# A change to a kernel

A Trainium2 kernel in raw Bass. Each change is traced through the code before it is run; then its result is given, and at the end why.

## The inputs

From the reference program:

~~~python
kernel_name = 'mk_flamingo_gated_d4_seqx_r8_5f686c'
~~~

The reference program's inputs, by name, type and shape:

~~~text
x: float32 [8, 128, 512]
ctx_4096: float32 [8, 128, 512]
mask_BxSxS2_bk0: bool [8, 128, 128]
g_xattn: float32 [4]
g_ffn: float32 [4]
L0_xattn_position_bias: float32 [32, 128, 128]
L0_xattn_ln_weight: float32 [512]
L0_xattn_w_q: float32 [4096, 512]
L0_xattn_w_k: float32 [4096, 512]
L0_xattn_w_v: float32 [4096, 512]
L0_xattn_w_out: float32 [512, 4096]
L0_ffn_W_base: float32 [512, 512]
L0_ffn_b_base: float32 [512]
L0_ffn_W_router: float32 [8, 512]
L0_ffn_A_stack: float32 [8, 16, 512]
L0_ffn_B_stack: float32 [8, 512, 16]
L1_xattn_Wq: float32 [1536, 512]
L1_xattn_Wk: float32 [384, 512]
L1_xattn_Wv: float32 [384, 512]
L1_xattn_Wo: float32 [512, 1536]
L1_ffn_W_base: float32 [512, 512]
L1_ffn_b_base: float32 [512]
L1_ffn_W_gate: float32 [8, 512]
L1_ffn_A: float32 [8, 16, 512]
L1_ffn_B: float32 [8, 512, 16]
L2_xattn_Wq: float32 [512, 512]
L2_xattn_bq: float32 [512]
L2_xattn_Wk: float32 [512, 512]
L2_xattn_bk: float32 [512]
L2_ffn_weight_q: int32 [512, 512]
L2_ffn_scale: float32 [512, 8]
L2_ffn_zp: float32 [512, 8]
L2_ffn_bias: float32 [512]
L3_xattn_Wq: float32 [512, 512]
L3_xattn_bq: float32 [512]
L3_xattn_Wk: float32 [512, 128]
L3_xattn_bk: float32 [128]
L3_xattn_Wv: float32 [512, 128]
L3_xattn_bv: float32 [128]
L3_xattn_Wo: float32 [512, 512]
L3_xattn_bo: float32 [512]
L3_ffn_w_gate: float32 [256, 512]
L3_ffn_s_wgate: float32 [256]
L3_ffn_w_up: float32 [256, 512]
L3_ffn_s_wup: float32 [256]
L3_ffn_w_down: float32 [512, 256]
L3_ffn_s_wdown: float32 [512]
L3_ffn_inv_gate: float32 [512]
L3_ffn_inv_up: float32 [512]
L3_ffn_inv_inter: float32 [256]
~~~

## The kernel

This version passes the check below. Parts that the changes do not touch are left out, as marked.

~~~python
from contextlib import ExitStack
import concourse.bass as bass
from concourse import mybir
F32 = mybir.dt.float32
F32R = mybir.dt.float32r
BF16 = mybir.dt.bfloat16
U8 = mybir.dt.uint8
U32 = mybir.dt.uint32
I32 = mybir.dt.int32
ALU = mybir.AluOpType
ACT = mybir.ActivationFunctionType
AX_X = mybir.AxisListType.X
P = 128
NB = 8
D = 512
DC = D // P
NPAIR = NB // 2
# ... lines 18 to 25 left out
G1 = H1 // KV1
# ... lines 27 to 37 left out
L0F, L1X, L1F, L2X, L2F, L3X, L3F = range(1, 8)
WHOLE = {L0F: 0, L1X: 1, L1F: 2, L3X: 3}
PARTS = {L1X: 0, L2X: 1, L2F: 2}
UNITS = 12
PASSES = ((0, 0), (0, 1), (1, 0))
def build(nc, A, out):
    with ExitStack() as ctx:
        sems = {}
        def S(name):
            if name not in sems:
                sems[name] = ctx.enter_context(nc.semaphore(name))
            return sems[name]
        def sb(stack, name, shape, dt=F32):
            return stack.enter_context(nc.sbuf_tensor(name, shape, dt))
# ... lines 52 to 96 left out
        f0base = sb(ctx_g, "f0base", [P, DC, D])
        ctx_g.close()
        xnTp = [sb(ctx_f, f"xnT_part{l}", [P, DC, PT2], F32R) for l in range(2)]
        for f in ("f0", "f1"):
            ffn[f] = dict(ra=sb(ctx_f, f + "ra", [P, DC, NE + NE * RANK]),
                          base=f0base if f == "f0" else sb(ctx_f, f + "base", [P, DC, D]), up=sb(ctx_f, f + "up", [P, D]))
        ctx_f.close()
        xh = sb(ctx_b, "xh", [P, 2, D], BF16)
        xs = sb(ctx_b, "xs", [P, 2, 2, D])
        qTs = sb(ctx_b, "qTs", [P, 2, DC, PT2])
        gu = sb(ctx_b, "gu", [P, 2, 2, I3])
        eg = sb(ctx_b, "eg", [P, 2, I3])
        sb(ctx_b, "ffn_rest", [P, 64])
        tb = {k: sb(ctx_b, "tb_" + k, [P, D]) for k in ("f0", "f1", "f2", "x3")}
        xn = sb(ctx_b, "xn", [P, 2, D])
        xnT = sb(ctx_b, "xnT", [P, DC, PT2])
        xb = sb(ctx_b, "xb", [P, 2, D])
        cTp = sb(ctx_b, "cTp", [P, DC, PT2])
        lg = sb(ctx_b, "lg", [P, 2, NE])
        m8 = sb(ctx_b, "m8", [P, 2, 8])
        i8 = sb(ctx_b, "i8", [P, 2, 8], U32)
        idxf = sb(ctx_b, "idxf", [P, 2, 2])
        e2 = sb(ctx_b, "e2", [P, 2, 1])
        tw = sb(ctx_b, "tw", [P, 2, 3])
        oh = sb(ctx_b, "oh", [P, 2, 3, NE])
        hs = sb(ctx_b, "hs", [P, 2, P])
        hsT = sb(ctx_b, "hsT", [P, 2, P])
        nm = sb(ctx_b, "nm", [P, 3, 8])
        sm = sb(ctx_b, "sm", [P, 3, 8])
        rs = sb(ctx_b, "rs", [P, 3, 8])
        ctx_1 = ExitStack()
        ctx_x = ExitStack()
        x_raw = sb(ctx_x, "x_raw", [P, NB, D])
        ctx_x.close()
        wq1 = [sb(ctx_1, f"wq1_{l}", [P, DC, H1 * HD1], F32R) for l in range(2)]
        wk1 = sb(ctx_1, "wk1", [P, DC, KV1 * HD1])
        wv1 = sb(ctx_1, "wv1", [P, DC, KV1 * HD1])
        wo1 = sb(ctx_1, "wo1", [P, NCH * KV1, D])
        ctx_x = ExitStack()
        wq1_raw = sb(ctx_x, "wq1_raw", [P, DC, H1 * HD1])
# ... lines 137 to 145 stand in the diff
        wq3 = sb(ctx_2, "wq3", [P, DC, D])
        wk3 = sb(ctx_2, "wk3", [P, DC, P])
        wv3 = sb(ctx_2, "wv3", [P, DC, P])
        wo3 = sb(ctx_2, "wo3", [P, G3, D])
        bq3 = sb(ctx_2, "bq3", [P, G3])
        bk3 = sb(ctx_2, "bk3", [P, 1])
        bv3 = sb(ctx_2, "bv3", [P, P])
        wg3 = sb(ctx_2, "wg3", [P, DC, 2 * I3])
        wd3 = sb(ctx_2, "wd3", [P, IC3, D])
        inv3 = sb(ctx_2, "inv3", [P, 2, D])
        invi = sb(ctx_2, "invi", [P, I3])
        sgu3 = sb(ctx_2, "sgu3", [P, 2, I3])
        sd3 = sb(ctx_2, "sd3", [P, D])
        ctx_p = ExitStack()
        wk2 = [sb(ctx_p, f"wk2_{l}", [P, DC, D], F32R) for l in range(2)]
        wq2 = [sb(ctx_p, f"wq2_{l}", [P, DC, D], F32R) for l in range(2)]
        bq2 = sb(ctx_p, "bq2", [P, DC])
        bk2 = sb(ctx_p, "bk2", [P, DC])
        w2q = sb(ctx_p, "w2q", [P, DC, D], I32)
        sc2 = sb(ctx_p, "sc2", [P, DC, D])
        zp2 = sb(ctx_p, "zp2", [P, DC, D])
        ctx_x = ExitStack()
        raw2 = {m: sb(ctx_x, f"w{m}2_raw", [P, DC, D]) for m in "kq"}
        ctx_x.close()
        w2 = [sb(ctx_p, f"w2_{l}", [P, DC, D], F32R) for l in range(2)]
        cTpp = [sb(ctx_p, f"cT_part{l}", [P, DC, PT2], F32R) for l in range(2)]
        ctk = sb(ctx_p, "ctk", [P, 2, D])
        q2 = sb(ctx_p, "q2", [P, DC, PT2])
        k2 = sb(ctx_p, "k2", [P, DC, PT2])
        p2 = sb(ctx_p, "p2", [P, 2, P])
        pT2 = sb(ctx_p, "pT2", [P, 2, P])
        ctx_p.close()
        ctx_p = ExitStack()
        vbd = sb(ctx_p, "vbd", [P, 2, KV3 * KV3_ROW])
        kmask = sb(ctx_p, "kmask", [P, 2, KV3 // 2])
        kbd = sb(ctx_p, "kbd", [P, 2, KV3, P])
        q3 = sb(ctx_p, "q3", [P, G3, PT2])
        p3 = sb(ctx_p, "p3", [P, 3, KV3, P])
        pT3 = sb(ctx_p, "pT3", [P, 2, KV3, P])
        y3 = sb(ctx_p, "y3", [P, 2, G3, P])
        qs = sb(ctx_p, "qs", [P, NPAIR, 2, 2, D])
        xsc = sb(ctx_p, "xsc", [P, NPAIR, 2, 2])
        am = sb(ctx_p, "am", [P, 2, 2])
        rsc = sb(ctx_p, "rsc", [P, 2, 2])
        sg = sb(ctx_p, "sg", [P, 2, I3])
        ih = sb(ctx_p, "ih", [P, 2, I3], BF16)
        it_ = sb(ctx_p, "it_", [P, 2, I3])
        iq = sb(ctx_p, "iq", [P, 2, I3])
        ami = sb(ctx_p, "ami", [P, 2])
        isc = sb(ctx_p, "isc", [P, NPAIR, 2])
        iri = sb(ctx_p, "iri", [P, 2])
        iT = sb(ctx_p, "iT", [P, 2, IC3, P])
        yd = sb(ctx_p, "yd", [P, 2, D])
        qc = p3[:].rearrange("p a h k -> p (a h k)")[:, 0:4 * D].rearrange("p (j w d) -> p j w d", j=2, w=2)
        ctx_p.close()
        ctx_2.close()
        ctx_b.close()
        x_dram = A["x"].rearrange("b s d -> s b d")
        out_dram = out.rearrange("b s d -> s b d")
        def row(ap):
            return ap.rearrange("(a n) -> a n", a=1).to_broadcast([P, ap.shape[0]])
        def pairs(eng, body):
            with eng.Fori(0, NPAIR - 1) as i:
                body(i)
            body(NPAIR - 1)
        def pairs_ahead(eng, body):
# ... lines 212 to 224 stand in the diff
            def load_w(m, n):
                if not (isinstance(n, int) and n == 0):
                    sp.wait_ge(S(f"w{m}_lo"), n)
                sp.dma_start(w_stage[m][:], A[f"w0{m}"][n]).then_inc(S(f"w{m}_ld"), 16)
            def load_bias(n, par):
                if not (isinstance(n, int) and n < 2):
                    sp.wait_ge(S("s_added"), 4 * (n - 1))
                sp.dma_start(pbias[:, par], A["pbias"][n].rearrange("h q k -> q h k")).then_inc(S(f"pb{par}_ld"), 16)
            for c in range(DC):
                sp.dma_start(c_raw[:, c, :], A["ctxT"][:, c, :]).then_inc(S(f"c{c}_loaded"), 16)
            load_w("k", 0)
            for k in range(NPAIR):
                sp.dma_start(x_res[:, 2 * k:2 * k + 2, :], x_dram[:, 2 * k:2 * k + 2, :]).then_inc(S(f"x{k}_loaded"), 16)
            load_w("v", 0)
            load_w("q", 0)
            for k, g in enumerate(("g_xattn", "g_ffn")):
                sp.dma_start(gates[:, 4 * k:4 * k + 4], row(A[g])).then_inc(S("g_loaded"), 16)
            sp.dma_start(ln_w[:], A["ln_w"]).then_inc(S("g_loaded"), 16)
            sp.dma_start(mask_raw, A["mask"].rearrange("b q k -> q b k")).then_inc(S("m_loaded"), 16)
            load_bias(0, 0)
            load_bias(1, 1)
            load_w("o", 0)
            load_w("k", 1)
            load_w("q", 1)
            def step(n, par):
                load_w("v", n)
                load_w("o", n)
                load_w("q", n + 1)
                load_w("k", n + 1)
                load_bias(n + 1, 1 - par)
            with sp.Fori(0, (NHP - 2) // 2) as it:
                step(2 * it + 1, 1)
                step(2 * it + 2, 0)
            load_w("v", NHP - 1)
            load_w("o", NHP - 1)
            sp.wait_ge(S("pj"), UNITS * (NHP - 1) + 4)
            def load_ffn(f):
                w = ffn[f]
                sp.dma_start(w["ra"][:, :, 0:NE], A[f + "r"]).then_inc(S(f + "_ld"), 16)
# ... lines 264 to 266 left out
            def load_ctx(i):
                sp.dma_start(cTp[:], A["ctxT"][:, :, bass.ds(i * PT2, PT2)]).then_inc(S("cT_ld"), 16)
            load_ffn("f0")
            for k in ("f0", "f1", "f2"):
                sp.dma_start(tb[k][:], row(A["b_" + k])).then_inc(S("tb_ld"), 16)
            load_ffn("f1")
            sp.wait_ge(S("pj"), UNITS * NHP)
            sp.dma_start(x_raw[:], x_dram).then_inc(S("x_again"), 16)
            load_ctx(0)
            sp.dma_start(tb["x3"][:], row(A["b_x3"])).then_inc(S("tb3_ld"), 16)
            sp.wait_ge(S("res"), NB)
            sp.dma_start(wq1_raw[:], A["wq1"]).then_inc(S("wq1_ld"), 16)
            for t, n in ((wk1, "wk1"), (wv1, "wv1")):
                sp.dma_start(t[:], A[n]).then_inc(S("x1_ld"), 16)
            sp.dma_start(wo1[:], A["wo1"]).then_inc(S("wo1_ld"), 16)
            def next_ctx(n, i):
                sp.wait_ge(S("cT_used"), n)
                load_ctx(i)
            with sp.Fori(1, NPAIR) as i:
                next_ctx(i, i)
            sp.wait_ge(S("res"), NB * (L1X + 1))
            next_ctx(NPAIR, 0)
            for m in "kq":
                sp.dma_start(raw2[m][:], A[f"w{m}2"]).then_inc(S(f"w{m}2_ld"), 16)
            for t, n in ((bq2, "bq2"), (bk2, "bk2")):
                sp.dma_start(t[:], A[n]).then_inc(S("x2_ld"), 16)
            sp.dma_start(ctk[:], A["ctx"][0:2].rearrange("b s d -> s b d")).then_inc(S("ctk_ld"), 16)
            sp.dma_start(w2q[:], A["w2q"]).then_inc(S("f2_ld"), 16)
            for c in range(DC):
                for h in range(2):
                    g = 2 * c + h
                    for t, n in ((sc2, "sc2"), (zp2, "zp2")):
                        sp.dma_start(t[h * NGROUP:(h + 1) * NGROUP, c, :],
                                     A[n][g:g + 1, :].to_broadcast([NGROUP, D])).then_inc(S("f2_ld"), 16)
            for t, n in ((wq3, "wq3"), (wk3, "wk3"), (wv3, "wv3"), (wo3, "wo3"), (bq3, "bq3"), (bk3, "bk3")):
                sp.dma_start(t[:], A[n]).then_inc(S("x3_ld"), 16)
            sp.dma_start(bv3[:], row(A["bv3"])).then_inc(S("x3_ld"), 16)
            sp.dma_start(wg3[:, :, 0:I3], A["wg3"]).then_inc(S("f3_ld"), 16)
            sp.dma_start(wg3[:, :, I3:], A["wu3"]).then_inc(S("f3_ld"), 16)
            sp.dma_start(wd3[:], A["wd3"]).then_inc(S("f3_ld"), 16)
# ... lines 307 to 316 stand in the diff
            with sp.Fori(0, NB) as b:
                sp.wait_ge(S("res"), NB * L3F + b + 1)
                sp.dma_start(out_dram[:, b, :], x_res[:, b, :]).then_inc(S("stored"), 16)
            sp.wait_ge(S("stored"), 16 * NB)
        @block.gpsimd
        def _(pool):
            pool.memset(neg_half[:], -0.5)
            pool.memset(ident[:], 0.0)
            pool.iota(iota8[:], pattern=[[1, NE]], base=0, channel_multiplier=0, allow_small_or_imprecise_dtypes=True)
            pool.drain()
            pool.affine_select(out=ident[:], in_=ident[:], compare_op=ALU.not_equal, fill=1.0, base=0,
                               pattern=[[-1, P]], channel_multiplier=1).then_inc(S("const_ready"), 1)
            def split(m, n):
                pool.wait_ge(S(f"w{m}_hi"), n + 1)
                pool.tensor_tensor(w_part[m][1][:], w_stage[m][:], w_part[m][0][:].bitcast(F32),
                                   ALU.subtract).then_inc(S(f"w{m}_lo"), 1)
            split("k", 0)
            pool.wait_ge(S("a_var"), 1)
            for src, dst in ((ve, rstd), (ms, rr)):
                e = pool.tensor_tensor(dst[:], src[:], neg_half[:], ALU.pow)
            e.then_inc(S("a_rstd"), 1)
            split("v", 0)
            split("q", 0)
            split("k", 1)
            split("q", 1)
            def weights(p):
                split("v", p + 1)
                split("o", p)
                split("q", p + 2)
                split("k", p + 2)
            with pool.Fori(0, NHP - 2) as p:
                weights(p)
            split("v", NHP - 1)
            split("o", NHP - 2)
            split("o", NHP - 1)
            def rsqrt(n):
                pool.wait_ge(S("var_ready"), n + 1)
                pool.tensor_tensor(rstd[:, 0:2], ve[:, 0:2], neg_half[:, 0:2], ALU.pow).then_inc(S("rstd_ready"), 1)
            def add_bias(L, i, t):
                for j in range(2):
                    pool.wait_ge(S("res"), NB * L + 2 * i + j - 1)
                    pool.tensor_tensor(xb[:, j, :], x_res[:, 2 * i + j, :], t[:], ALU.add).then_inc(S("xb_ready"), 1)
            rsqrt(0)
# ... lines 360 to 367 stand in the diff
                for c in range(c0, c1):
                    e = pool.tensor_tensor(parts[1][:, c, :], raw[:, c, :], parts[0][:, c, :].bitcast(F32), ALU.subtract)
                if c1 == DC:
                    e.then_inc(S(name + "_lo"), 1)
# ... lines 372 to 384 stand in the diff
                    context_rest(i + 1)
            pairs_ahead(pool, x2_pool)
            rest(w2, zp2, "w2")
            pool.wait_ge(S("res"), NB * (L2X + 1))
            pool.memset(kmask[:], 1.0)
            pool.memset(vbd[:], 0.0)
            pool.drain()
            pool.affine_select(out=kmask[:], in_=kmask[:], compare_op=ALU.is_ge, fill=0.0, base=0,
                               pattern=[[-HD3, 2], [-2 * HD3, KV3 // 2]], channel_multiplier=1)
            pool.drain()
            pool.affine_select(out=kmask[:], in_=kmask[:], compare_op=ALU.is_ge, fill=0.0, base=HD3 - 1,
                               pattern=[[HD3, 2], [2 * HD3, KV3 // 2]], channel_multiplier=-1).then_inc(S("kmask_ready"), 1)
            pairs_ahead(pool, ffn_pool(L2F, tb["f2"]))
            def f3_rsqrt(n):
                pool.wait_ge(S("f3_var"), n + 1)
                pool.tensor_tensor(rstd[:, 2:4], ve[:, 2:4], neg_half[:, 2:4], ALU.pow).then_inc(S("f3_rstd"), 1)
            def f3_smooth(n, j, w):
                pool.wait_ge(S("f3_xh"), 2 * n + j + 1)
                pool.tensor_tensor(xs[:, j, w, :], xh[:, j, :], inv3[:, w, :], ALU.mult).then_inc(S("f3_xs"), 1)
            pool.wait_ge(S("f3_ld"), 9 * 16)
            pool.wait_ge(S("tb_ready"), 2)
            def x3_pool(i, first, last):
                for u in range(U3):
                    pool.wait_ge(S("x3_rs"), U3 * i + u + 1)
                    pool.tensor_tensor(p3[:, u % 3, 0:4], p3[:, u % 3, 0:4],
                                       rs[:, u % 3, 0:4].unsqueeze(2).to_broadcast([P, 4, P]),
                                       ALU.mult).then_inc(S("x3_p0"), 1)
                    if u == 2:
                        add_bias(L3X, i, tb["x3"])
                    if u == 3 and not first:
                        f3_rsqrt(i - 1)
                    if u == 4 and not last:
                        rsqrt(NPAIR * (L3X - 1) + i + 1)
                    if u >= G3 and not first:
                        f3_smooth(i - 1, (u - G3) // 2, u % 2)
            x3_pool(0, True, False)
            with pool.Fori(1, NPAIR - 1) as i:
                x3_pool(i, False, False)
            x3_pool(NPAIR - 1, False, True)
            f3_rsqrt(NPAIR - 1)
# ... lines 425 to 433 left out
        def _(act):
# ... lines 435 to 521 left out
            with act.Fori(0, (NHP - 2) // 2) as it:
# ... lines 523 to 526 left out
            def store_xnT(L, i):
                for j in range(2):
                    act.wait_ge(S("tr"), NB * (L - 1) + 2 * i + j + 1)
                    src, t = bank(j).rearrange("p (c t) -> p c t", c=DC), slice(j * P, (j + 1) * P)
                    if L in WHOLE:
                        act.activation(xnT[:, :, t], src, ACT.Copy).then_inc(S("xnT_ready"), 1)
                    if L in PARTS:
# ... lines 534 to 539 left out
            def store_next(L, i, last):
                store_xnT(L + 1 if last else L, 0 if last else i + 1)
            def ffn_act(L):
                second = int(L == L1F)
                def body(i, last):
                    for j in range(2):
                        act.wait_ge(S("ffn_top"), NB * second + 2 * i + j + 1)
                        act.activation(e2[:, j, :], m8[:, j, 0:1], ACT.Exp, bias=m8[:, j, 1:2], scale=-1.0)\
                           .then_inc(S("ffn_e2"), 1)
                    for j in range(2):
                        act.wait_ge(S("ffn_hst"), NB * second + 2 * i + j + 1)
                        act.activation(hsT[:, j, :], bank(2 + j)[:, 256:256 + P], ACT.Copy).then_inc(S("ffn_hsT"), 1)
                    store_next(L, i, last)
                return body
            def x1_act(i, last):
                for c in range(NCH):
# ... lines 556 to 558 left out
                    act.activation(k1[c * BLK:(c + 1) * BLK, G1 - 1].rearrange("p b (s t) -> p b s t", s=2), src[HD1:P],
                                   ACT.Copy).then_inc(S("k1_ready"), 1)
                def queries(kv):
                    for c0, c1 in ((0, 2), (2, 3)):
# ... lines 563 to 566 left out
                        for c in range(c0, c1):
                            e = act.activation(q1[c * BLK:(c + 1) * BLK, kv % 2, G1 - 1, :], src[HD1:P, c - c0], ACT.Copy,
                                               scale=float(HD1) ** -0.5)
                        e.then_inc(S("q1_ready"), 1)
                def probs(kv, b):
                    act.wait_ge(S("x1_max"), 8 * i + 2 * kv + b + 1)
                    s = banks2[1 + b][:].rearrange("p a (h k) -> p (a h) k", h=2)
                    for h in range(G1):
                        e = act.activation(p1[:, b, h, :], s[:, h, :], ACT.Exp, bias=nm[:, b, h:h + 1],
# ... lines 576 to 620 left out
                def probs(u, h):
                    act.wait_ge(S("x3_max"), 2 * (U3 * i + u) + h + 1)
                    s = banks2[2 - u % 2][:, h, :].rearrange("p (h k) -> p h k", h=4)
                    for k in range(4):
                        n = 4 * h + k
                        e = act.activation(p3[:, u % 3, n, :], s[:, k, :], ACT.Exp, bias=nm[:, u % 3, n:n + 1],
                                           accum_out=sm[:, u % 3, n:n + 1])
                    e.then_inc(S("x3_e"), 1)
                def probsT(u):
                    for h in range(2):
                        act.wait_ge(S("x3_tp"), 2 * (U3 * i + u) + h + 1)
                        act.activation(pT3[:, u % 2, 4 * h:4 * h + 4, :], bank(h).rearrange("p (h t) -> p h t", h=4), ACT.Copy)\
                           .then_inc(S("x3_pT"), 1)
                probs(0, 0)
                probs(0, 1)
                probs(1, 0)
                for u in range(U3):
                    probsT(u)
                    if u + 1 < U3:
                        probs(u + 1, 1)
                    if u + 2 < U3:
                        probs(u + 2, 0)
                if not last:
                    store_xnT(L3X, i + 1)
            def f3_input(i):
                for j in range(2):
                    for w in range(2):
                        act.wait_ge(S("f3_tr"), 4 * i + 2 * j + w + 1)
                        act.activation(qTs[:, w, :, j * P:(j + 1) * P], bank(2 * j + w).rearrange("p (c t) -> p c t", c=DC),
                                       ACT.Copy, bias=-ROUND).then_inc(S("f3_qT"), 1)
            def f3_exp(i):
                for j in range(2):
                    act.wait_ge(S("f3_g"), 2 * i + j + 1)
                    act.activation(eg[:, j, :], gu[:, j, 0, :], ACT.Exp, scale=-1.0).then_inc(S("f3_e"), 1)
            def f3_inner(i):
                for j in range(2):
                    act.wait_ge(S("f3_itr"), 2 * i + j + 1)
                    act.activation(iT[:, j], bank(j)[:, 0:I3].rearrange("p (c t) -> p c t", c=IC3), ACT.Copy,
                                   bias=-ROUND).then_inc(S("f3_iT"), 1)
            store_xnT(L0F, 0)
# ... lines 661 to 674 stand in the diff
            act.wait_ge(S("bias_scaled"), 2)
            pairs_ahead(act, x3_act)
            f3_input(0)
            f3_exp(0)
            with act.Fori(0, NPAIR - 1) as i:
                f3_input(i + 1)
                f3_inner(i)
                f3_exp(i + 1)
            f3_inner(NPAIR - 1)
        @block.tensor
        def _(pe):
            pe.sem_inc(S("o_done"), 1)
            pe.wait_ge(S("const_ready"), 1)
            def unit(p, par, u, order):
                if not (isinstance(p, int) and p == 0 and order < 2):
                    pe.wait_ge(S("pj_out"), UNITS * p + order - 1)
                dst = bank(order % 2)
                if u < 8:
                    w, t = (wv_["q"], xT) if u < 4 else (wv_["k"], cT)
                    h, half = (u % 4) // 2, u % 2
                    n = 0
                    for c in range(DC):
                        if isinstance(p, int) and p == 0 and order == 0:
                            pe.wait_ge(S("c_lo"), c + 1)
                        for l, r in PASSES:
                            mm = pe.matmul(dst, w[l][:, c, h * P:(h + 1) * P], t[r][:, c, half * 512:(half + 1) * 512],
                                           start=n == 0, stop=n == 3 * DC - 1)
                            n += 1
                else:
                    for k in range(2):
                        b, n = 2 * (u - 8) + k, 0
                        for c in range(DC):
                            for l, r in PASSES:
                                mm = pe.matmul(dst[:, k * PT2:(k + 1) * PT2], cT[l][:, c, b * P:(b + 1) * P],
                                               wv_["v"][r][:, c, :], start=n == 0, stop=n == 3 * DC - 1)
                                n += 1
                mm.then_inc(S("pj"), 1)
            pe.wait_ge(S("wk_lo"), 1)
            for u in range(4, 8):
                unit(0, 0, u, u - 4)
# ... lines 715 to 817 left out
            with pe.Fori(0, (NHP - 2) // 2) as it:
# ... lines 819 to 822 left out
            def turn_half(L, i, j):
                pe.wait_ge(S("xn_ready"), NB * (L - 1) + 2 * i + j + 1)
# ... lines 825 to 827 left out
            def turn_xn(L, i):
                for j in range(2):
                    turn_half(L, i, j)
            def turn_next(L, i, last):
                turn_xn(L + 1 if last else L, 0 if last else i + 1)
            def wait_xnT(L, i, j):
                pe.wait_ge(S("xnT_ready"), NB * WHOLE[L] + 2 * i + j + 1)
            def wait_parts(L, i, j):
                pe.wait_ge(S("xnT_lo"), NB * PARTS[L] + 2 * i + j + 1)
# ... lines 837 to 843 left out
            def ffn_pe(L, f):
                w, second = ffn[f], int(L == L1F)
                def body(i, last):
                    for j in range(2):
                        wait_xnT(L, i, j)
                        for c in range(DC):
                            mm = pe.matmul(bank(2 + j)[:, 0:NE + P], xnT[:, c, j * P:(j + 1) * P], w["ra"][:, c, :],
                                           start=c == 0, stop=c == DC - 1)
                        mm.then_inc(S("ffn_ra"), 1)
                    for j in range(2):
                        pe.wait_ge(S("res"), NB * L + 2 * i + j - 1)
                        for c in range(DC):
                            pe.matmul(bank(4 + j), xnT[:, c, j * P:(j + 1) * P], w["base"][:, c, :],
                                      start=c == 0, stop=False)
                    for j in range(2):
                        pe.wait_ge(S("ffn_hs"), NB * second + 2 * i + j + 1)
                        pe.transpose(bank(2 + j)[:, 256:256 + P], hs[:, j, :], ident[:]).then_inc(S("ffn_hst"), 1)
                    turn_next(L, i, last)
                    for j in range(2):
                        pe.wait_ge(S("ffn_hsT"), NB * second + 2 * i + j + 1)
                        pe.matmul(bank(4 + j), hsT[:, j, :], w["up"][:], start=False, stop=True).then_inc(S("ffn_out"), 1)
                pe.wait_ge(S(f + "_ld"), 64)
                pairs_ahead(pe, body)
            def x1_pe(i, last):
                pe.wait_ge(S("cT_ld"), 16 * (i + 1))
                for n in range(NCH):
                    if n == 2:
                        pe.wait_ge(S("res"), NB * L1X)
                    for s, t in enumerate((cTp, xnT)):
                        if n == 0 and s == 1:
                            wait_xnT(L1X, i, 1)
                        for c in range(DC):
                            mm = pe.matmul(bank(2 + n)[:, s * PT2:(s + 1) * PT2], wk1[:, c, n * P:(n + 1) * P],
                                           t[:, c, :], start=c == 0, stop=c == DC - 1)
                    mm.then_inc(S("k1_mm"), 1)
                def queries(kv, c0, c1):
                    for k in range(c0, c1):
                        n = (NCH * kv + k) * P
                        mm = split_product(bank(6 + k // 2)[:, (k % 2) * PT2:(k % 2 + 1) * PT2],
                                           lambda l, c: wq1[l][:, c, n:n + P], lambda r, c: xnTp[r][:, c, :])
                        if k > 0:
# ... lines 885 to 890 stand in the diff
                        if 2 * b + s < NCH:
                            pe.wait_ge(S("k1_ready"), NCH * i + 2 * b + s + 1)
                        for c in range(DC):
                            mm = pe.matmul(bank(2 + 2 * b + s)[:, 0:KV1 * HD1], t[:, c, b * P:(b + 1) * P], wv1[:, c, :],
                                           start=c == 0, stop=c == DC - 1)
                        mm.then_inc(S("v1_mm"), 1)
                pe.drain().then_inc(S("cT_used"), 1)
                def scores(kv, b):
                    for h in range(G1):
                        mm = pe.matmul(bank(2 + 2 * b + h // 2)[:, (h % 2) * PT2:(h % 2 + 1) * PT2],
                                       q1[:, kv % 2, h, b * P:(b + 1) * P], k1[:, kv, b, :], start=True, stop=True)
                    mm.then_inc(S("x1_s"), 1)
                def turn(kv, b):
                    n = 8 * i + 2 * kv + b
                    pe.wait_ge(S("x1_p"), n + 1)
                    for s in range(2):
                        for h in range(G1):
                            mm = pe.transpose(bank(s)[:, h * P:(h + 1) * P], p1[:, b, h, s * P:(s + 1) * P], ident[:])
                        mm.then_inc(S("x1_tp"), 1)
                def attend(kv, b):
                    n = 8 * i + 2 * kv + b
                    for s in range(2):
                        pe.wait_ge(S(f"x1_pT{s}"), n + 1)
                        mm = pe.matmul(bank(2 + 2 * b)[0:HD1], v1[:, b, s, kv * HD1:(kv + 1) * HD1], pT1[:, s, :],
                                       start=s == 0, stop=s == 1)
                    mm.then_inc(S("x1_pv"), 1)
                def project(b, n0, n1):
                    for n in range(n0, n1):
                        mm = pe.matmul(bank(6 + b), at1[:, n, b * P:(b + 1) * P], wo1[:, n, :], start=n == 0,
                                       stop=n == NCH * KV1 - 1)
                    if n1 == NCH * KV1:
                        mm.then_inc(S("x1_out"), 1)
                for kv in range(KV1):
                    pe.wait_ge(S("q1_ready"), 8 * i + 2 * kv + 2)
                    for b in range(2):
                        if kv == 0:
                            pe.wait_ge(S("v1_ready"), 4 * i + 2 * b + 2)
                        else:
                            pe.wait_ge(S("x1_at"), 8 * i + 2 * kv - 1 + b)
                        scores(kv, b)
                    if kv + 1 < KV1:
                        queries(kv + 1, 0, 2)
# ... lines 933 to 938 stand in the diff
                    attend(kv, 0)
                    turn(kv, 1)
                    attend(kv, 1)
                pe.wait_ge(S("x1_at"), 8 * i + 7)
                project(0, NCH * (KV1 - 1), NCH * KV1)
                turn_next(L1X, i, last)
                pe.wait_ge(S("x1_at"), 8 * i + 8)
                project(1, 0, NCH * KV1)
            def x2_product(w, t, b0, done):
                for oc in range(DC):
                    mm = split_product(bank(b0 + oc // 2)[:, (oc % 2) * PT2:(oc % 2 + 1) * PT2],
                                       lambda l, c: w[l][:, c, oc * P:(oc + 1) * P], lambda r, c: t[r][:, c, :])
                    if oc % 2 == 1:
                        mm.then_inc(S(done), 1)
            def x2_keys(i):
                pe.wait_ge(S("cT_lo"), i + 1)
                x2_product(wk2, cTpp, 4, "k2_mm")
            def x2_pe(i, last):
                wait_parts(L2X, i, 1)
                x2_product(wq2, xnTp, 2, "q2_mm")
                pe.wait_ge(S("q2_ready"), 2 * i + 2)
                pe.wait_ge(S("k2_ready"), 4 * i + 4)
                pe.wait_ge(S("res"), NB * L2X + 2 * i)
                for j in range(2):
                    for c in range(DC):
                        mm = pe.matmul(bank(6 + j)[:, 0:P], q2[:, c, j * P:(j + 1) * P], k2[:, c, j * P:(j + 1) * P],
                                       start=c == 0, stop=c == DC - 1)
                    mm.then_inc(S("x2_s"), 1)
                turn_next(L2X, i, last)
                if not last:
                    x2_keys(i + 1)
                for j in range(2):
                    pe.wait_ge(S("x2_p"), 2 * i + j + 1)
                    pe.transpose(bank(2 + j)[:, 0:P], p2[:, j, :], ident[:]).then_inc(S("x2_tp"), 1)
                pe.wait_ge(S("ctk_ld"), 16 * (i + 1))
                for j in range(2):
                    pe.wait_ge(S("x2_pT"), 2 * i + j + 1)
                    pe.matmul(bank(6 + j), pT2[:, j, :], ctk[:, j, :], start=True, stop=True).then_inc(S("x2_out"), 1)
            def f2_pe(i, last):
                for j in range(2):
                    wait_parts(L2F, i, j)
                    pe.wait_ge(S("res"), NB * L2F + 2 * i + j - 1)
                    mm = split_product(bank(4 + j), lambda l, c: xnTp[l][:, c, j * P:(j + 1) * P], lambda r, c: w2[r][:, c, :])
                    mm.then_inc(S("f2_out"), 1)
                    turn_half(L3X if last else L2F, 0 if last else i + 1, j)
# ... lines 984 to 1038 left out
                    turn(u)
                    if u + 2 < U3:
                        scores(u + 2)
                    attend(u)
                    if u == G3 + 1:
                        x3_project(i, 0)
                if last:
                    x3_project(i, 1)
                else:
                    turn_xn(L3X, i + 1)
                    x3_keys_values(i + 1)
            def f3_turn(i):
                for j in range(2):
                    for w in range(2):
                        pe.wait_ge(S("f3_q"), 4 * i + 2 * j + w + 1)
                        for c in range(DC):
                            mm = pe.transpose(bank(2 * j + w)[:, c * P:(c + 1) * P], qc[:, j, w, c * P:(c + 1) * P], ident[:])
                        mm.then_inc(S("f3_tr"), 1)
            def f3_gate_up(i):
                if not (isinstance(i, int) and i == 0):
                    pe.wait_ge(S("f3_g"), 2 * i)
                for j in range(2):
                    for w in range(2):
                        pe.wait_ge(S("f3_qT"), 4 * i + 2 * j + w + 1)
                        for c in range(DC):
                            mm = pe.matmul(bank(4 + j)[:, w * I3:(w + 1) * I3], qTs[:, w, c, j * P:(j + 1) * P],
                                           wg3[:, c, w * I3:(w + 1) * I3], start=c == 0, stop=c == DC - 1)
                    mm.then_inc(S("f3_gu"), 1)
            def f3_down(i):
                for j in range(2):
                    pe.wait_ge(S("f3_iq"), 2 * i + j + 1)
                    for c in range(IC3):
                        mm = pe.transpose(bank(j)[:, c * P:(c + 1) * P], iq[:, j, c * P:(c + 1) * P], ident[:])
                    mm.then_inc(S("f3_itr"), 1)
                pe.wait_ge(S("f3_yd"), 2 * i + 1)
                for j in range(2):
                    pe.wait_ge(S("f3_iT"), 2 * i + j + 1)
                    for c in range(IC3):
                        mm = pe.matmul(bank(6 + j), iT[:, j, c, :], wd3[:, c, :], start=c == 0, stop=c == IC3 - 1)
                    mm.then_inc(S("f3_out"), 1)
# ... lines 1079 to 1086 stand in the diff
            pe.wait_ge(S("res"), NB * L2X)
            x2_keys(0)
            pe.wait_ge(S("wq2_lo"), 1)
            pairs_ahead(pe, x2_pe)
            pe.wait_ge(S("w2_lo"), 1)
            pairs_ahead(pe, f2_pe)
            pe.wait_ge(S("x3_ld"), 7 * 16)
            pe.wait_ge(S("res"), NB * L3X)
            x3_keys_values(0)
            x3_pe(0, True, False)
            with pe.Fori(1, NPAIR - 1) as i:
                x3_pe(i, False, False)
            x3_pe(NPAIR - 1, False, True)
            pe.wait_ge(S("f3_ld"), 9 * 16)
            pe.sem_inc(S("f3_yd"), 1)
            f3_turn(0)
            f3_gate_up(0)
            pe.wait_ge(S("res"), NB * L3F)
            with pe.Fori(0, NPAIR - 1) as i:
                f3_turn(i + 1)
                f3_gate_up(i + 1)
                f3_down(i)
            f3_down(NPAIR - 1)
        @block.vector
        def _(dve):
            dve.sem_inc(S("at_lo"), 1)
            dve.sem_inc(S("o_added"), 2)
            for c in range(DC):
                dve.wait_ge(S("c_hi"), c + 1)
                dve.tensor_tensor(cT[1][:, c, :], c_raw[:, c, :], cT[0][:, c, :].bitcast(F32),
                                  ALU.subtract).then_inc(S("c_lo"), 1)
            for b in range(NB):
                if b % 2 == 0:
                    dve.wait_ge(S(f"x{b // 2}_loaded"), 16)
                dve.bn_stats(stat[:, b, :], x_res[:, b, :])
            dve.drain()
            for b in range(NB):
                dve.bn_aggr(mv[:, b, :], stat[:, b, :])
            dve.drain()
            dve.tensor_scalar(ve[:], mv[:, :, 1], EPS, None, ALU.add)
# ... lines 1127 to 1169 left out
            def head_pair(p, par, it, hold=False, last=False):
# ... lines 1171 to 1193 left out
                def rest(g):
                    dve.wait_ge(S("at_hi"), 4 * p + g + 1)
                    at = slice((g % 2) * 512, (g % 2 + 1) * 512)
                    dve.tensor_tensor(atT[1][:, g // 2, at], bank(5), atT[0][:, g // 2, at].bitcast(F32), ALU.subtract)\
                       .then_inc(S("at_lo"), 1)
# ... lines 1199 to 1201 left out
                if last:
# ... lines 1203 to 1211 left out
                    rest(0)
# ... lines 1213 to 1218 left out
                    rest(1)
                    norm(3)
                    rest(2)
                else:
                    scores(0)
                    norm(0)
                    for g in range(1, 4):
                        scores(g)
                        norm(g)
                        rest(g - 1)
                if last:
# ... lines 1230 to 1235 left out
                    rest(3)
# ... lines 1237 to 1247 left out
                else:
                    rest(3)
# ... lines 1250 to 1252 left out
            with dve.Fori(0, (NHP - 2) // 2) as it:
# ... lines 1254 to 1258 left out
            for k, g in (("f0", 4), ("f1", 5), ("f2", 6)):
                e = dve.tensor_scalar(tb[k][:], tb[k][:], gates[:, g:g + 1], None, ALU.mult)
# ... lines 1261 to 1264 left out
            def next_apply(L, i):
                ln_apply(NPAIR * (L - 1) + i + 1, 2 * i + 2 if not isinstance(i, int) else (2 * i + 2) % NB)
            def part_lo(L, i, j):
                if L in PARTS:
                    dve.wait_ge(S("xnT_hi"), NB * PARTS[L] + 2 * i + j + 1)
# ... lines 1270 to 1272 left out
            def next_lo(L, i, last):
                for j in range(2):
                    part_lo(L + 1 if last else L, 0 if last else i + 1, j)
# ... lines 1276 to 1278 left out
            def ffn_dve(L, gate, scaling):
                second = int(L == L1F)
                def body(i, last):
# ... lines 1282 to 1312 left out
                    next_apply(L, i)
                    next_lo(L, i, last)
# ... lines 1315 to 1318 left out
                pairs_ahead(dve, body)
# ... lines 1320 to 1322 left out
            def x1_dve(i, last):
# ... lines 1324 to 1328 left out
                def row_max(kv, b):
                    dve.wait_ge(S("x1_s"), 8 * i + 2 * kv + b + 1)
                    dve.tensor_reduce(nm[:, b, 0:G1], banks2[1 + b][:].rearrange("p a (h k) -> p (a h) k", h=2), AX_X, ALU.max,
                                      negate=True).then_inc(S("x1_max"), 1)
                def norm(kv, b):
                    dve.wait_ge(S("x1_e"), 8 * i + 2 * kv + b + 1)
                    recip_scale(b, G1)
                    for h in range(G1):
                        e = dve.tensor_scalar(p1[:, b, h, :], p1[:, b, h, :], rs[:, b, h:h + 1], None, ALU.mult)
                    e.then_inc(S("x1_p"), 1)
                def attended(kv, b):
# ... lines 1340 to 1343 left out
                    src, t = bank(2 + 2 * b).rearrange("p (h t) -> p h t", h=G1), slice(b * P, (b + 1) * P)
                    dve.tensor_copy(at1[0:HD1, NCH * kv:NCH * kv + NCH, t], src[0:HD1, 0:NCH])
                    for c in range(NCH):
                        e = dve.tensor_copy(at1[HD1:P, NCH * kv + c, t], src[c * BLK:(c + 1) * BLK, G1 - 1])
# ... lines 1348 to 1384 left out
            def f2_dve(i, last):
                next_stats(i)
                next_apply(L2F, i)
                for j in range(2):
# ... lines 1389 to 1391 left out
                    if not last:
                        part_lo(L2F, i + 1, j)
# ... lines 1394 to 1532 left out
            ffn_dve(L0F, 4, 2.0)
            pairs_ahead(dve, x1_dve)
            ffn_dve(L1F, 5, 1.0)
# ... lines 1536 to 1549 left out
            dve.tensor_scalar(tb["x3"][:], tb["x3"][:], gates[:, 3:4], None, ALU.mult).then_inc(S("tb_ready"), 1)
# ... lines 1551 to 1555 left out
            with dve.Fori(1, NPAIR - 1) as i:
# ... lines 1557 to 1578 left out
            with dve.Fori(1, NPAIR - 1) as i:
                f3_step(i)
            f3_products(NPAIR - 1)
def kernel(**inputs):
# ... lines 1583 to 1585 left out
    I = {k: np.asarray(v) for k, v in inputs.items()}
# ... lines 1587 to 1592 left out
    def packed(w):
        w = w.reshape(-1, G1, NCH, BLK, D)
        return np.concatenate([w[:, 0:NCH].reshape(-1, NCH, HD1, D), w[:, G1 - 1]], axis=2).reshape(-1, D)
# ... lines 1596 to 1599 left out
    arrays = {
# ... lines 1601 to 1612 left out
        "wq1": chunks(packed(I["L1_xattn_Wq"]).T), "wk1": chunks(packed(I["L1_xattn_Wk"]).T),
        "wv1": chunks(I["L1_xattn_Wv"].T), "wo1": chunks(packed(I["L1_xattn_Wo"].T)),
        "wq2": chunks(I["L2_xattn_Wq"].T), "wk2": chunks(I["L2_xattn_Wk"].T),
# ... lines 1616 to 1634 left out
~~~

## The check

Each version is built for the chip and then run in the instruction-level simulator with its race detector on. The run must end, and the outputs must be finite and agree with the reference within bounds. A version can fail by a data race, a semaphore race, a deadlock, NaN or inf, wrong values, a read of memory that it has not written, or a refusal by the build. The simulator fills memory that was never written with NaN and refuses most reads of bytes that still belong to an earlier tile.

## Change 1, to the kernel above

~~~diff
--- before.py
+++ after.py
@@ -137,9 +137,9 @@
         ctx_x.close()
         q1 = sb(ctx_1, "q1", [HD1, 2, G1, PT2])
         at1 = sb(ctx_1, "at1", [P, NCH * KV1, PT2])
+        p1 = sb(ctx_1, "p1", [P, 2, G1, 2 * P])
         k1 = sb(ctx_1, "k1", [HD1, KV1, 2, 2 * P])
         v1 = sb(ctx_1, "v1", [P, 2, 2, KV1 * HD1])
-        p1 = sb(ctx_1, "p1", [P, 2, G1, 2 * P])
         pT1 = sb(ctx_1, "pT1", [P, 2, G1 * P])
         ctx_1.close()
         ctx_2 = ExitStack()
@@ -212,13 +212,15 @@
             with eng.Fori(0, NPAIR - 1) as i:
                 body(i, False)
             body(NPAIR - 1, True)
-        def pairs_split(eng, body, late, end):
+        def pairs_split(eng, body, third, fourth, end):
             with eng.Fori(0, NPAIR - 2) as i:
                 body(i, False)
+            third()
             body(NPAIR - 2, False)
-            late()
+            fourth()
             body(NPAIR - 1, True)
             end()
+        nothing = lambda: None
         block = ctx.enter_context(nc.Block())
         @block.sync
         def _(sp):
@@ -307,10 +309,14 @@
             for t, n in ((inv3[:, 0], "invg"), (inv3[:, 1], "invu"), (invi[:], "invi"), (sgu3[:, 0], "sg3"),
                          (sgu3[:, 1], "su3"), (sd3[:], "sd3")):
                 sp.dma_start(t, row(A[n])).then_inc(S("f3_ld"), 16)
-            with sp.Fori(1, NPAIR) as i:
-                next_ctx(NPAIR + i, i)
+            def next_ctk(i):
                 sp.wait_ge(S("res"), NB * L2X + 2 * i)
                 sp.dma_start(ctk[:], A["ctx"][bass.ds(2 * i, 2)].rearrange("b s d -> s b d")).then_inc(S("ctk_ld"), 16)
+            next_ctx(NPAIR + 1, 1)
+            with sp.Fori(1, NPAIR - 1) as i:
+                next_ctx(NPAIR + i + 1, i + 1)
+                next_ctk(i)
+            next_ctk(NPAIR - 1)
             next_ctx(2 * NPAIR, 0)
             with sp.Fori(1, NPAIR) as i:
                 next_ctx(2 * NPAIR + i, i)
@@ -360,8 +366,11 @@
             pool.wait_ge(S("tb_ready"), 1)
             def ffn_pool(L, t):
                 def body(i, last):
+                    if L == L2F:
+                        rsqrt(NPAIR * (L - 1) + i + 1)
                     add_bias(L, i, t)
-                    rsqrt(NPAIR * (L - 1) + i + 1)
+                    if L != L2F:
+                        rsqrt(NPAIR * (L - 1) + i + 1)
                 return body
             def rest(parts, raw, name, n=1, c0=0, c1=DC):
                 pool.wait_ge(S(name + "_hi"), n)
@@ -372,13 +381,13 @@
             def context_rest(i):
                 rest(cTpp, cTp, "cT", i + 1)
                 pool.drain().then_inc(S("cT_used"), 1)
-            pairs_split(pool, ffn_pool(L0F, tb["f0"]), lambda: rest(wq1, wq1_raw, "wq1", 1, 0, 2),
+            pairs_split(pool, ffn_pool(L0F, tb["f0"]), nothing, lambda: rest(wq1, wq1_raw, "wq1", 1, 0, 2),
                         lambda: rest(wq1, wq1_raw, "wq1", 1, 2, DC))
             pairs(pool, lambda i: rsqrt(NPAIR * (L1X - 1) + i + 1))
             def x2_late():
                 rest(wk2, raw2["k"], "wk2")
                 context_rest(0)
-            pairs_split(pool, ffn_pool(L1F, tb["f1"]), x2_late, lambda: rest(wq2, raw2["q"], "wq2"))
+            pairs_split(pool, ffn_pool(L1F, tb["f1"]), nothing, x2_late, lambda: rest(wq2, raw2["q"], "wq2"))
             def x2_pool(i, last):
                 rsqrt(NPAIR * (L2X - 1) + i + 1)
                 if not last:
@@ -661,14 +670,14 @@
             def x1_late():
                 act.wait_ge(S("wq1_ld"), 16)
                 high(wq1[0], wq1_raw[:], "wq1")
-            pairs_split(act, ffn_act(L0F), x1_late, lambda: None)
+            pairs_split(act, ffn_act(L0F), x1_late, nothing, nothing)
             pairs_ahead(act, x1_act)
             def x2_late():
                 for m, w in (("k", wk2), ("q", wq2)):
                     act.wait_ge(S(f"w{m}2_ld"), 16)
                     high(w[0], raw2[m][:], f"w{m}2")
                 context_high(0)
-            pairs_split(act, ffn_act(L1F), x2_late, lambda: None)
+            pairs_split(act, ffn_act(L1F), x2_late, nothing, nothing)
             act.wait_ge(S("bias_scaled"), 1)
             pairs_ahead(act, x2_act)
             pairs_ahead(act, lambda i, last: store_next(L2F, i, last))
@@ -885,6 +894,7 @@
                             mm.then_inc(S("q1_mm"), 1)
                 pe.wait_ge(S("res"), NB * L1X + 2 * i)
                 wait_parts(L1X, i, 1)
+                pe.wait_ge(S("wq1_lo"), 1)
                 queries(0, 0, NCH)
                 for b in range(2):
                     for s, t in enumerate((cTp, xnT)):
@@ -933,6 +943,7 @@
                         turn(kv, 0)
                         queries(kv + 1, 2, NCH)
                     else:
+                        pe.wait_ge(S("wo1_ld"), 16)
                         project(0, 0, 2 * NCH)
                         turn(kv, 0)
                         project(0, 2 * NCH, 3 * NCH)
@@ -1079,8 +1090,6 @@
             turn_xn(L0F, 0)
             ffn_pe(L0F, "f0")
             pe.wait_ge(S("x1_ld"), 32)
-            pe.wait_ge(S("wo1_ld"), 16)
-            pe.wait_ge(S("wq1_lo"), 1)
             pairs_ahead(pe, x1_pe)
             ffn_pe(L1F, "f1")
             pe.wait_ge(S("wk2_lo"), 1)
~~~

### Trace

1. The hunks in order.
- Allocation: `p1` moves ahead of `k1` and `v1`.
- `pairs_split` gains a `third` slot before `body(NPAIR - 2)`, and `nothing` is a no-op.
- SP: the `cTp`/`ctk` refill loop is skewed; it touches `cT_used`, `cT_ld`, `res`, `ctk_ld`.
- Pool: `rsqrt` comes before `add_bias` for L2F only, and the split calls take an extra argument.
- Act: `x1_late` and `x2_late` move one pair earlier.
- PE: the `wq1_lo` and `wo1_ld` waits move into `x1_pe`.

2. Allocation, in bytes per partition. The `packed` helper and the `(0, 2), (2, 3)` loop fit NCH = 3, G1 = 4, BLK = 32 and HD1 = 96; `8 * i + 2 * kv + b` fits KV1 = 4. `wq1_raw` is then 4·1536·4 = 24576, and it starts where `q1` starts. `q1` is 2·4·256·4 = 8192 and `at1` is 12·256·4 = 12288, together 20480. The old `k1` (8192) began at 20480, so its first 4096 bytes lay on `wq1_raw`. Now `p1` (2·4·256·4 = 8192) lies at 20480 to 28672, and `k1` starts at 28672, past 24576. The total is unchanged, so space is not a question. The constants themselves are in left-out lines.

3. Does anything write over `wq1_raw` while Pool still reads it? With the wait moved, PE issues the `wk1` matmuls and `k1` is written before `wq1_lo`. `k1` and `v1` now lie beyond the raw bytes. `q1` is written after `q1_mm`, whose matmuls in `queries(0, 0, NCH)` follow `pe.wait_ge(S("wq1_lo"), 1)`. `p1` is written after `x1_max`, hence after `scores` and after the queries. `at1` comes after `attend`. The moved wait orders all three remaining overlays.

4. Does any query product run before the wait? The first call in the body is `queries(0, 0, NCH)`, directly after it; the calls for `kv + 1` follow. `wq1_lo` gets one increment, when `c1 == DC`, and the constant 1 in every trip is met. For `wo1`, the first `project` is in the `else` branch (kv = 3) after `pe.wait_ge(S("wo1_ld"), 16)`; the two later ones follow on the same queue. `wk1` and `wv1` are still covered by `x1_ld` at 32.

5. PSUM: can the earlier key matmuls hit banks that L0F still uses? They go to banks 2, 3 and 4. Bank 4 is guarded by `pe.wait_ge(S("res"), NB * L1X)`, which is 16. In banks 2 and 3 the last L0F users are the `ffn_ra` readers and Act's `hsT` copy. The copy raises `ffn_hsT`, which PE awaited before the last `up` matmul. The DVE logits are consumed before `hs` can exist, and PE waited on `ffn_hs`. The DVE lines are left out, but that data dependence covers the logits the printed code shows.

6. Pool liveness: `wq1_lo` comes after the last L0F Pool body. That body's `add_bias` waits `res` ≥ 8 + 6 + 1 − 1 = 14 and its `rsqrt` waits for the statistics of L1X's first pair. Neither needs PE's L1X work, so the PE wait cannot close a cycle.

7. Act's `x1_late` before body(2). It waits `wq1_ld`, which SP issues after `res` ≥ 8, with no L0F result needed. `wq1` lies on `x_raw`, last used for those eight `res` counts. The wait is met while L0F runs. Pool's `rest` for chunks 0 and 1 stays in the slot before the last body, and its `wq1_hi` comes earlier.

8. Act's `x2_late` before L1F body(2). It needs `wk2_ld`, `wq2_ld` and the fifth `cTp` load. SP issues these after `res` ≥ 24 and `cT_used` ≥ 4, both reached at the end of L1X. `wk2`, `wq2` and `cTpp` overlay L1X buffers, including the moved `k1`; their readers come no later than the last projection and so before `res` 24. The raw loads wait on that same count. `w2` is 2·8192 and lies exactly on the two raw tensors, so `cTpp` sits beyond them.

9. SP refills by hand. `next_ctx(5, 1)` waits `cT_used` 5, given by `context_rest(0)`. Trip i = 1: `next_ctx(6, 2)` waits 6, from `x2_pool(0)`, then `next_ctk(1)` waits `res` 34. Trip i = 2: `next_ctx(7, 3)` waits 7, from `x2_pool(1)`, then `next_ctk(2)` waits 36. Then `next_ctk(3)` waits 38, and `next_ctx(8, 0)` waits 8, from `x2_pool(2)`. Is there a cycle? `ctk` for pair 1 depends on pair 0's context work, and `ctk` for pair 2 on pair 1's; each precedes its consumer by a pair. Load counts and order of `cT_ld` and `ctk_ld` are unchanged.

10. The skew removes an ordering. The load of context 2 formerly followed `res` ≥ 34, which implied that `x2_keys(1)` had read `cTpp`. Could `context_high(2)` now overwrite `cTpp` too early? Its lines are left out. Compare trip 0: context 1 was always loaded after `cT_used` 5 alone, with no `res` wait between, while `x2_keys(0)` runs after `res` 32. So the SP wait never protected that first overwrite of `cTpp`; the protection there has to be in Act's body, and `pairs_ahead` runs that same body in `Fori(0, NPAIR - 1)`, trips 1 and 2 included. This closes by inference, not on a printed wait.

11. `cTp` itself: Pool drains before raising `cT_used`, Act's read precedes `cT_hi`, and L2X's PE reads `cTpp`. The refill has no reader left to disturb. `ctk` keeps its `res` guard.

12. L2F Pool order: `rsqrt` now precedes `add_bias`. `f2_dve` begins with `next_stats(i)`, then `next_apply`, so the variance does not wait for this pair's `xb`. At i = 0 it needs pair 1 after L2X; at i = 3 it needs pair 0 after L2F, finished long before. Neither direction makes a cycle. `rstd` is rewritten after the new variance, which DVE computes after the previous apply; `xb` keeps its `res` waits.

13. Operands: no compute instruction is new, `bass.ds` with an integer start is already used in `load_ctx(0)`, and loop expressions such as `NPAIR + i + 1` are ordinary.

14. Weighing: no fault is found. The riskiest new accesses are the early `k1` writes, closed by `p1` taking the overlaid bytes, and the earlier context load, closed by trip 0's lack of an SP guard. The forecast is a pass, with leftover doubt on Act's hidden `context_high` wait.

Verdict before the run: it passes the check (chance of passing: 86 in 100).

### Result

The version passed the check.

## Why change 1 passed

A near version failed with a data race:

~~~text
RaceCondition: Single-core race (core 0)
WRITE(k1) without proper synchronization with prior op READ(wq1_raw) which is Pool instruction #92, but this WRITE is only synchronized with Pool instructions through #90.
Prior Instruction I-386 :  PL TensorTensor out=[dt.float32r@wq1_1_set+4608:[[6144, 128], [1, 1536]]] in=[dt.float32@wq1_raw_set+4608:[[6144, 128], [1, 1536]], dt.float32@wq1_0_set+4608:[[6144, 128], [1, 1536]]] op=AluOpType.subtract  update:S[wq1_lo]++1
[cut]
~~~

From that version to this one:

~~~diff
--- before.py
+++ after.py
@@ -138,7 +138,7 @@
         q1 = sb(ctx_1, "q1", [HD1, 2, G1, PT2])
         at1 = sb(ctx_1, "at1", [P, NCH * KV1, PT2])
+        p1 = sb(ctx_1, "p1", [P, 2, G1, 2 * P])
         k1 = sb(ctx_1, "k1", [HD1, KV1, 2, 2 * P])
         v1 = sb(ctx_1, "v1", [P, 2, 2, KV1 * HD1])
-        p1 = sb(ctx_1, "p1", [P, 2, G1, 2 * P])
         pT1 = sb(ctx_1, "pT1", [P, 2, G1 * P])
         ctx_1.close()
~~~

The change lets PE start L1X's `wk1` products before Pool has finished the low part of `wq1`, because `pe.wait_ge(S("wq1_lo"), 1)` now stands just before `queries(0, 0, NCH)`. Act then writes `k1` from those products, with no wait on Pool's last read of `wq1_raw`. `wq1_raw` and `q1` are allocated from the same offset. The message gives 6144 float32 elements per partition, so the raw tensor spans 24576 bytes. `q1` and `at1` fill 20480.

In the near version `k1` follows at once and shares 4096 bytes with `wq1_raw`. Its message names exactly that pair: WRITE(k1) against READ(wq1_raw), Pool instruction #92, the subtract that raises `wq1_lo`, while the write was ordered only through #90.

Here `p1 = sb(ctx_1, "p1", [P, 2, G1, 2 * P])` takes bytes 20480 to 28672, and `k1` and `v1` begin beyond the raw tensor. The tensors that still overlap it, `q1`, `at1` and `p1`, are all written after query products that follow the moved wait: `q1` from `q1_mm`, `p1` from scores of `q1`, `at1` from the attention. In the kernel before the change, the `wq1_lo` wait ahead of `pairs_ahead(pe, x1_pe)` protected `k1`.

On a chip. No chip run of this version is shown, and a pass in the simulator leaves that open.

The trace in hindsight. The forecast was right. Steps 2 and 3 decided it: 24576 against 20480 and 28672, and the order of `q1`, `p1` and `at1` behind the moved wait; the near version's message confirms the overlap.

Step 8 is right that "`cTpp` sits beyond them": `raw2` and `w2` start at one offset and each hold 2·8192 bytes, so `cTpp` starts where both end. Step 4 miscounts the `project` calls: three follow the first, not two; all of them come after the `wo1_ld` wait on PE's queue, so its conclusion stands.

Step 10 rested on inference about the left-out `context_high`, and step 5 partly on left-out DVE lines. The pass settles both for the simulator only.

To carry over. When a wait is moved later past instructions that write buffers overlaying a raw staging tensor, add up the byte ranges and check that every tensor still overlapping it is written only after the moved wait.
